# Gated edge message passing, node update and normalised graph convolution

A Trainium2 kernel in raw Bass, and a series of changes to it. Each change is traced through the code, then its result is given.

The edges are handled in 98 groups of 1024, two groups to a turn, over two passes of 49 turns. In the first pass GpSimd gathers source rows, TensorE transposes them and multiplies by the first-layer weights, ScalarE applies Gelu and the Tanh gate, and VectorE forms the gated values. TensorE then reduces each group with one-hot matrices into an 80-node window, which VectorE adds to `acc1`. Node blocks of 128 follow the groups with a lag: `block1a` and `block1b` compute the update, the norms and the table for the second pass, which gathers from that table, sums into `acc2` and writes the output. Group buffers come in pairs indexed by u, each engine runs its own program, and semaphore counts are the ordering between engines.

## The inputs

The reference program's inputs, by name, type and shape:

~~~text
x: float32 [6250, 96]
src: int32 [100000]
dst: int32 [100000]
edge_attr_32: float32 [100000, 32]
edge_weight: float32 [100000]
L0_gnn_mW1: float32 [128, 96]
L0_gnn_mb1: float32 [96]
L0_gnn_mW2: float32 [96, 96]
L0_gnn_mb2: float32 [96]
L0_gnn_gW1: float32 [128, 96]
L0_gnn_gb1: float32 [96]
L0_gnn_gW2: float32 [96, 1]
L0_gnn_gb2: float32 [1]
L0_gnn_uW1: float32 [192, 96]
L0_gnn_ub1: float32 [96]
L0_gnn_uW2: float32 [96, 96]
L0_gnn_ub2: float32 [96]
L0_gnn_ln_g: float32 [96]
L0_gnn_ln_b: float32 [96]
L1_gnn_W: float32 [96, 96]
L1_gnn_b: float32 [96]
~~~

## The kernel

This version passes the check below.

~~~python
import concourse.bass as bass
from concourse import mybir
from contextlib import ExitStack
P = 128
N, E = 6250, 100000
ND, ED = 96, 32
TG = 8
GE = TG * P
TURNS = -(-E // (2 * GE))
NG = 2 * TURNS
NT = NG * TG
NB = -(-N // P)
NP = NB * P
W = 80
NW = -(-NP // W)
AW = NP + 2 * W
VC = ND + 2
HC = 2 * ND
LAG = 2
SQUASH_AFTER = 1
EPS = 1e-5
ROOT_SEED = float(0x5F3759DF)
assert ND + ED == P and NB == TURNS
def gnn_kernel(nc, t, out):
    fp32, i32, bf16 = mybir.dt.float32, mybir.dt.int32, mybir.dt.bfloat16
    ALU = mybir.AluOpType
    ACT = mybir.ActivationFunctionType
    AX = mybir.AxisListType.X
    ds = bass.ds
    x1s_table = nc.dram_tensor("x1s_table", [NP, ND], fp32, kind="Internal").ap()
    ctx = ExitStack()
    with ctx:
        def sb(name, shape, dt=fp32):
            return ctx.enter_context(nc.sbuf_tensor(name, shape, dt))
        def sem(name):
            return ctx.enter_context(nc.semaphore(name))
        ident = sb("ident", [P, P])
        before = sb("before", [P, NG])
        ones = sb("ones", [P, P])
        ones_b = sb("ones_b", [P, P], bf16)
        iota_w = sb("iota_w", [P, W])
        iota_i = sb("iota_i", [P, W], i32)
        win_i = sb("win_i", [P, NW], i32)
        win_off = sb("win_off", [P, NW])
        due_i = sb("due_i", [P, 1], i32)
        due = sb("due", [P, 1])
        pick_w = sb("pick_w", [P, 1])
        w1 = sb("w1", [P, HC])
        b1 = sb("b1", [3, 2, HC])
        b1_rest = sb("b1_rest", [3, 2, HC])
        b1_part = sb("b1_part", [3, 2, HC])
        b1_sum = sb("b1_sum", [3, 2, HC])
        b1_hi = sb("b1_hi", [3, 2, HC], bf16)
        b1_split = sb("b1_split", [P, 2, HC], bf16)
        gw2 = sb("gw2", [P, ND])
        gb2 = sb("gb2", [P, 1])
        half_gb2 = sb("half_gb2", [P, 1])
        mw2 = sb("mw2", [ND + 1, ND])
        uw1x = sb("uw1x", [ND + 1, ND])
        uw1a = sb("uw1a", [ND, ND])
        uw2 = sb("uw2", [ND + 1, ND])
        w_gcn = sb("w_gcn", [ND, ND])
        ln_g = sb("ln_g", [P, ND])
        ln_b = sb("ln_b", [P, ND])
        b_gcn = sb("b_gcn", [P, ND])
        dst_rows = sb("dst_rows", [NG, GE], i32)
        lo = sb("lo", [NG, 1])
        hi = sb("hi", [NG, 1])
        reach = sb("reach", [NG, 1])
        crossed = sb("crossed", [NG, NW])
        extra = sb("extra", [NG, 1])
        spread = sb("spread", [NG, 3 * NG + 1])
        lo_all = sb("lo_all", [P, NG])
        steer = sb("steer", [1, 3 * NG + 1], i32)
        dst_i = sb("dst_i", [P, NT], i32)
        dst_rel = sb("dst_rel", [P, NT])
        weight = sb("weight", [P, NT])
        x_t = sb("x_t", [ND + 1, NP])
        x_nat = sb("x_nat", [P, NB, ND])
        x1b = sb("x1b", [P, NB, ND])
        dinv = sb("dinv", [P, NB])
        acc1 = sb("acc1", [VC, AW])
        acc2 = sb("acc2", [ND, AW])
        idx = [sb(f"idx{u}", [P, TG], i32) for u in range(2)]
        rows = [sb(f"rows{u}", [P, TG, ND]) for u in range(2)]
        feat = [sb(f"feat{u}", [P, GE]) for u in range(2)]
        hid = [sb(f"hid{u}", [P, TG, HC]) for u in range(2)]
        vals = [sb(f"vals{u}", [P, TG, VC]) for u in range(2)]
        hot = [sb(f"hot{u}", [P, TG, W]) for u in range(2)]
        logit = [sb(f"logit{u}", [P, TG]) for u in range(2)]
        squash = [sb(f"squash{u}", [P, TG]) for u in range(2)]
        prod = sb("prod", [P, TG, ND])
        far_rel = sb("far_rel", [P, TG])
        far_hot = sb("far_hot", [P, TG, W])
        agg_t = sb("agg_t", [ND, P])
        upd_t = sb("upd_t", [ND + 1, P])
        wsum = sb("wsum", [P, P])
        h = sb("h", [P, ND])
        h_g = sb("h_g", [P, ND])
        h2 = sb("h2", [P, ND])
        h2_c = sb("h2_c", [P, ND])
        xs = sb("xs", [P, ND])
        y = sb("y", [P, ND])
        stats = sb("stats", [P, 2, 6])
        mv = sb("mv", [P, 2, 2])
        rin = sb("rin", [P, 3])
        root = sb("root", [P, 3])
        step = sb("step", [P, 3])
        deg = sb("deg", [P, 1])
        def psum(name):
            return ctx.enter_context(nc.psum_tensor(name, [P, 512], fp32))
        ps_xt = [psum(f"ps_xt{k}") for k in range(2)]
        ps_hid = [psum(f"ps_hid{k}") for k in range(2)]
        ps_win = [psum(f"ps_win{k}") for k in range(2)]
        ps_bt = psum("ps_bt")
        ps_bn = psum("ps_bn")
        s_win_in = sem("s_win_in")
        s_dst = sem("s_dst")
        s_w1 = sem("s_w1")
        s_wts = sem("s_wts")
        s_nodes = sem("s_nodes")
        s_const = sem("s_const")
        s_fill = sem("s_fill")
        s_chain = sem("s_chain")
        s_spread = sem("s_spread")
        s_bcast = sem("s_bcast")
        s_steer = sem("s_steer")
        s_bias = sem("s_bias")
        s_idx = [sem(f"s_idx{u}") for u in range(2)]
        s_edge = [sem(f"s_edge{u}") for u in range(2)]
        s_rows = [sem(f"s_rows{u}") for u in range(2)]
        s_xt = sem("s_xt")
        s_feat = sem("s_feat")
        s_pre = sem("s_pre")
        s_gelu = sem("s_gelu")
        s_logit = sem("s_logit")
        s_squash = sem("s_squash")
        s_vals = sem("s_vals")
        s_win = sem("s_win")
        s_acc = sem("s_acc")
        s_far_hot = sem("s_far_hot")
        s_far_win = sem("s_far_win")
        s_wsum = sem("s_wsum")
        s_agg = sem("s_agg")
        s_aggc = sem("s_aggc")
        s_upre = sem("s_upre")
        s_ugelu = sem("s_ugelu")
        s_upd = sem("s_upd")
        s_updr = sem("s_updr")
        s_xs = sem("s_xs")
        s_xst = sem("s_xst")
        s_xstc = sem("s_xstc")
        s_xsw = sem("s_xsw")
        s_idx2 = [sem(f"s_idx2{u}") for u in range(2)]
        s_rows2 = [sem(f"s_rows2{u}") for u in range(2)]
        s_hot2 = sem("s_hot2")
        s_win2 = [sem(f"s_win2{u}") for u in range(2)]
        s_acc2 = sem("s_acc2")
        s_far_hot2 = sem("s_far_hot2")
        s_far_win2 = sem("s_far_win2")
        s_sum2 = sem("s_sum2")
        s_fin = sem("s_fin")
        s_finr = sem("s_finr")
        s_y = sem("s_y")
        s_out = sem("s_out")
        def at(eng, place):
            return place if isinstance(place, int) else eng.snap(place)
        def wait(eng, s, count):
            if not isinstance(count, int) or count > 0:
                eng.wait_ge(s, count)
        def run_pass(eng, step_fn, block_a=None, block_b=None, lag_b=LAG + 1, close=None, finish=None):
            def first_part(b):
                if block_a is not None:
                    block_a(b)
            def second_part(b):
                if block_b is not None:
                    block_b(b)
            def turn(i, easy):
                if not (isinstance(i, int) and i == 0):
                    step_fn(i, 0, easy)
                step_fn(i, 1, easy)
                if easy and not (isinstance(i, int) and i < lag_b):
                    second_part(i - lag_b)
                if easy and not (isinstance(i, int) and i < LAG):
                    first_part(i - LAG)
            step_fn(0, 0, True)
            eng.wait_ge(s_steer, 1)
            hard = eng.value_load(steer[0:1, 3 * NG:3 * NG + 1], min_val=0, max_val=NG * NW)
            with eng.If(hard < 1):
                for i in range(lag_b):
                    turn(i, True)
                with eng.Fori(lag_b, TURNS) as i:
                    turn(i, True)
                if close is not None:
                    close(True)
                for b in range(TURNS - lag_b, NB - LAG - 1):
                    second_part(b)
                for b in range(NB - LAG, NB):
                    first_part(b)
                    second_part(b - 1)
                second_part(NB - 1)
                if finish is not None:
                    finish()
            with eng.Else():
                turn(0, False)
                with eng.Fori(1, TURNS) as i:
                    turn(i, False)
                if close is not None:
                    close(False)
                if block_a is not None:
                    first_part(0)
                    with eng.Fori(1, NB) as b:
                        first_part(b)
                        second_part(b - 1)
                    second_part(NB - 1)
                    if finish is not None:
                        finish()
        src_view = t["src_t"].rearrange("p (g c) -> p g c", g=NG)
        edge_view = t["edge_t"].rearrange("f (g c) -> f g c", g=NG)
        x1s_view = x1s_table.rearrange("(b p) c -> p b c", p=P)
        out_view = out.rearrange("(b p) c -> p b c", p=P)
        def flat(ap):
            return ap.rearrange("p a b -> p (a b)")
        WTS = [(w1[:, 0:ND], t["mW1"]), (w1[:, ND:HC], t["gW1"]),
               (b1[:, 0, 0:ND], t["mb1_3"]), (b1[:, 0, ND:HC], t["gb1_3"]),
               (b1[:, 1, 0:ND], t["mb1_3"]), (b1[:, 1, ND:HC], t["gb1_3"]),
               (gw2[:, :], t["gW2"]), (gb2[:, :], t["gb2"]),
               (mw2[0:ND, :], t["mW2"]), (mw2[ND:ND + 1, :], t["mb2"]),
               (uw1x[0:ND, :], t["uW1"][0:ND, :]), (uw1x[ND:ND + 1, :], t["ub1"]),
               (uw1a[:, :], t["uW1"][ND:HC, :]),
               (uw2[0:ND, :], t["uW2"]), (uw2[ND:ND + 1, :], t["ub2"]),
               (w_gcn[:, :], t["W"]), (ln_g[:, :], t["ln_g"]), (ln_b[:, :], t["ln_b"]),
               (b_gcn[:, :], t["b"])]
        N_W1 = 6
        W1_LANDED, WTS_LANDED = 16 * N_W1, 16 * (len(WTS) - N_W1)
        block = ctx.enter_context(nc.Block())
        @block.sync
        def _(sp):
            def load_idx(i, u):
                g = at(sp, 2 * i + u)
                wait(sp, s_xt, 2 * g - 2)
                sp.dma_start(idx[u][:, :], src_view[:, ds(g, 1), :].rearrange("p o c -> p (o c)")).then_inc(s_idx[u], 16)
            def load_edges(i, u):
                g = at(sp, 2 * i + u)
                wait(sp, s_gelu, 4 * g - 4)
                sp.dma_start(feat[u][ND:P, :], edge_view[:, ds(g, 1), :].rearrange("p o c -> p (o c)")).then_inc(s_edge[u], 16)
            def load1(i, u, easy):
                if isinstance(i, int) and i == 0:
                    return
                load_idx(i, u)
                load_edges(i, u)
            load_idx(0, 0)
            load_idx(0, 1)
            sp.dma_start(dst_rows[:, :], t["dst_rows"]).then_inc(s_win_in, 16)
            load_edges(0, 0)
            for dst, src in WTS[:N_W1]:
                sp.dma_start(dst, src).then_inc(s_w1, 16)
            sp.dma_start(dst_i[:, :], t["dst_t"]).then_inc(s_dst, 16)
            sp.dma_start(weight[:, :], t["weight_t"]).then_inc(s_dst, 16)
            for dst, src in WTS[N_W1:]:
                sp.dma_start(dst, src).then_inc(s_wts, 16)
            load_edges(0, 1)
            sp.dma_start(x_t[:, :], t["x_t"]).then_inc(s_nodes, 16)
            sp.dma_start(x_nat[:, :, :], t["x_nat"].rearrange("(b p) c -> p b c", p=P)).then_inc(s_nodes, 16)
            run_pass(sp, load1)
            def load2(i, u, easy):
                g = at(sp, 2 * i + u)
                if isinstance(i, int) and i == 0:
                    sp.wait_ge(s_xt, 2 * (NG - 1 + u))
                wait(sp, s_win2[u], i)
                sp.dma_start(idx[u][:, :], src_view[:, ds(g, 1), :].rearrange("p o c -> p (o c)")).then_inc(s_idx2[u], 16)
            run_pass(sp, load2)
        @block.gpsimd
        def _(pool):
            def gathers(landed, u, table, place, idx_sem, rows_sem, known):
                pool.wait_ge(*known)
                pool.wait_ge(idx_sem[u], landed)
                for k in range(TG):
                    nc.gpsimd.indirect_dma_start(
                        out=place[u][:, k, :], out_offset=None, in_=table,
                        in_offset=bass.IndirectOffsetOnAxis(ap=idx[u][:, k:k + 1], axis=0)).then_inc(rows_sem[u], 16)
            def const(ins):
                ins.then_inc(s_const, 1)
                return 1
            n_const = 0
            gathers(16, 0, t["x_nat"], rows, s_idx, s_rows, (s_idx[0], 16))
            n_const += const(nc.gpsimd.memset(ident[:, :], 0.0))
            n_const += const(nc.gpsimd.memset(ones[:, :], 1.0))
            n_const += const(nc.gpsimd.memset(ones_b[:, :], 1.0))
            n_const += const(nc.gpsimd.iota(iota_i[:, :], [[1, W]], base=0, channel_multiplier=0))
            n_const += const(nc.gpsimd.iota(win_i[:, :], [[W, NW]], base=0, channel_multiplier=0))
            n_const += const(nc.gpsimd.iota(due_i[:, :], [[0, 1]], base=-P * (LAG - 1), channel_multiplier=P // 2))
            pool.wait_ge(s_const, n_const)
            n_const += const(nc.gpsimd.affine_select(out=ident[:, :], in_=ident[:, :], compare_op=ALU.not_equal, fill=1.0,
                                                     base=0, pattern=[[-1, P]], channel_multiplier=1))
            n_const += const(nc.gpsimd.affine_select(out=before[:, :], in_=ones[:, 0:NG], compare_op=ALU.is_gt, fill=0.0,
                                                     base=0, pattern=[[1, NG]], channel_multiplier=-1))
            n_const += const(nc.gpsimd.affine_select(out=pick_w[:, :], in_=ones[:, 0:1], compare_op=ALU.is_gt, fill=0.0,
                                                     base=-ND, pattern=[[0, 1]], channel_multiplier=1))
            assert n_const == N_CONST
            gathers(16, 1, t["x_nat"], rows, s_idx, s_rows, (s_idx[1], 16))
            with pool.Fori(32, 16 * TURNS + 1, 16) as landed:
                for u in range(2):
                    gathers(landed, u, t["x_nat"], rows, s_idx, s_rows, (s_idx[u], 16))
            pool.wait_ge(s_xsw, 16 * NB)
            with pool.Fori(16, 16 * TURNS + 1, 16) as landed:
                for u in range(2):
                    gathers(landed, u, x1s_table, rows, s_idx2, s_rows2, (s_xsw, 16 * NB))
        @block.tensor
        def _(pe):
            pe.wait_ge(s_const, N_CONST)
            pe.wait_ge(s_spread, 1)
            nc.tensor.matmul(ps_bn[:, 0:3 * NG + 1], ones[0:NG, :], spread[:, :], start=True, stop=True).then_inc(s_bcast, 1)
            def window(g, u, easy, lhs, rws, acc_sem, win_sem, far_hot_sem, far_win_sem):
                wait(pe, acc_sem, g - 1)
                for k in range(TG):
                    mm = nc.tensor.matmul(ps_win[u][0:rws, 0:W], lhs[u][:, k, :], hot[u][:, k, :],
                                          start=(k == 0), stop=(k == TG - 1))
                mm.then_inc(win_sem, 1)
                if easy:
                    return
                more = pe.value_load(steer[0:1, ds(NG + g, 1)], min_val=0, max_val=NW - 1)
                with pe.If(more > 0):
                    done = pe.value_load(steer[0:1, ds(2 * NG + g, 1)], min_val=0, max_val=NW * NG)
                    with pe.Fori(1, more + 1) as w:
                        pe.wait_ge(far_hot_sem, done + w)
                        for k in range(TG):
                            mm = nc.tensor.matmul(ps_win[u][0:rws, 0:W], lhs[u][:, k, :], far_hot[:, k, :],
                                                  start=(k == 0), stop=(k == TG - 1))
                        mm.then_inc(far_win_sem, 1)
            def window1(g, u, easy):
                pe.wait_ge(s_vals, g + 1)
                window(g, u, easy, vals, VC, s_acc, s_win, s_far_hot, s_far_win)
            def step1(i, u, easy):
                g = 2 * i + u
                pe.wait_ge(s_rows[u], 16 * TG * (i + 1))
                for k in range(TG):
                    if k % (TG // 2) == 0:
                        wait(pe, s_feat, 2 * g - 1 + k // (TG // 2))
                    mm = nc.tensor.transpose(ps_xt[k // 4][0:ND, P * (k % 4):P * (k % 4 + 1)], rows[u][:, k, :], ident[:, :])
                    if k % 4 == 3:
                        mm.then_inc(s_xt, 1)
                for j in range(TG // 2):
                    if j == 0:
                        if isinstance(g, int) and g == 0:
                            pe.wait_ge(s_w1, W1_LANDED)
                            pe.wait_ge(s_bias, 1)
                        pe.wait_ge(s_edge[u], 16 * (i + 1))
                    if j % 2 == 0:
                        pe.wait_ge(s_feat, 2 * g + j // 2 + 1)
                    wait(pe, s_gelu, 4 * g + j - 1)
                    nc.tensor.matmul(ps_hid[j % 2][:, 0:2 * HC], ones_b[:, :], flat(b1_split[:, :, :]), start=True, stop=False)
                    for q in range(2):
                        k = 2 * j + q
                        mm = nc.tensor.matmul(ps_hid[j % 2][:, HC * q:HC * (q + 1)], feat[u][:, P * k:P * (k + 1)], w1[:, :],
                                              start=False, stop=(q == 1))
                    mm.then_inc(s_pre, 1)
                if not (isinstance(g, int) and g == 0):
                    window1(g - 1, 1 - u, easy)
            def close1(easy):
                window1(NG - 1, 1, easy)
            def block1a(b):
                if isinstance(b, int) and b >= NB - LAG:
                    pe.wait_ge(s_acc, NG)
                else:
                    pe.wait_ge(s_acc, 2 * b + 2 * LAG)
                if isinstance(b, int) and b == 0:
                    pe.wait_ge(s_wts, WTS_LANDED)
                    pe.wait_ge(s_nodes, 32)
                    pe.wait_ge(s_fill, 1)
                wait(pe, s_xstc, b - 1)
                nc.tensor.matmul(ps_bt[0:ND, 0:P], mw2[:, :], acc1[0:ND + 1, ds(P * b, P)], start=True, stop=True).then_inc(s_agg, 1)
                pe.wait_ge(s_aggc, b + 1)
                nc.tensor.matmul(ps_bt[0:ND, P:2 * P], uw1x[:, :], x_t[:, ds(P * b, P)], start=True, stop=False)
                nc.tensor.matmul(ps_bt[0:ND, P:2 * P], uw1a[:, :], agg_t[:, :], start=False, stop=True).then_inc(s_upre, 1)
                wait(pe, s_updr, b)
                pe.wait_ge(s_wsum, b + 1)
                nc.tensor.matmul(ps_bn[:, ND:ND + 1], wsum[ND:VC, :], pick_w[ND:VC, :], start=True, stop=True)
                pe.wait_ge(s_ugelu, b + 1)
                nc.tensor.matmul(ps_bn[:, 0:ND], upd_t[:, :], uw2[:, :], start=True, stop=True).then_inc(s_upd, 1)
            def block1b(b):
                wait(pe, s_xstc, b)
                pe.wait_ge(s_xs, b + 1)
                nc.tensor.transpose(ps_bt[0:ND, 2 * P:3 * P], xs[:, :], ident[:, :]).then_inc(s_xst, 1)
            run_pass(pe, step1, block1a, block1b, LAG + 2, close=close1)
            def step2(i, u, easy):
                g = 2 * i + u
                pe.wait_ge(s_rows2[u], 16 * TG * (i + 1))
                pe.wait_ge(s_hot2, g + 1)
                window(g, u, easy, rows, ND, s_acc2, s_win2[u], s_far_hot2, s_far_win2)
            def block2(b):
                pe.wait_ge(s_sum2, b + 1)
                wait(pe, s_finr, b)
                nc.tensor.matmul(ps_bn[:, 0:ND], agg_t[:, :], w_gcn[:, :], start=True, stop=True).then_inc(s_fin, 1)
            run_pass(pe, step2, block2)
        @block.scalar
        def _(act):
            def step1(i, u, easy):
                g = 2 * i + u
                for m in range(2):
                    act.wait_ge(s_xt, 2 * g + m + 1)
                    nc.scalar.activation(feat[u][0:ND, 4 * P * m:4 * P * (m + 1)], ps_xt[m][0:ND, :], ACT.Copy).then_inc(s_feat, 1)
                wait(act, s_vals, g - 1)
                for j in range(TG // 2):
                    act.wait_ge(s_pre, 4 * g + j + 1)
                    nc.scalar.activation(flat(hid[u][:, 2 * j:2 * j + 2, :]), ps_hid[j % 2][:, 0:2 * HC], ACT.Gelu).then_inc(s_gelu, 1)
                    if j == SQUASH_AFTER and not (isinstance(g, int) and g == 0):
                        squash1(g - 1, 1 - u)
            def squash1(g, u):
                act.wait_ge(s_logit, g + 1)
                nc.scalar.activation(squash[u][:, :], logit[u][:, :], ACT.Tanh, bias=half_gb2[:, :], scale=0.5).then_inc(s_squash, 1)
            def close1(easy):
                squash1(NG - 1, 1)
            def block1a(b):
                wait(act, s_upd, b)
                act.wait_ge(s_agg, b + 1)
                nc.scalar.activation(agg_t[:, :], ps_bt[0:ND, 0:P], ACT.Copy).then_inc(s_aggc, 1)
                nc.scalar.activation(wsum[ND:VC, :], acc1[ND:VC, ds(P * b, P)], ACT.Copy).then_inc(s_wsum, 1)
                act.wait_ge(s_upre, b + 1)
                nc.scalar.activation(upd_t[0:ND, :], ps_bt[0:ND, P:2 * P], ACT.Gelu).then_inc(s_ugelu, 1)
            def block1b(b):
                b = at(act, b)
                act.wait_ge(s_xs, b + 1)
                act.dma_start(x1s_view[:, ds(b, 1), :], xs[:, :].rearrange("p (o c) -> p o c", o=1)).then_inc(s_xsw, 16)
                act.wait_ge(s_xst, b + 1)
                nc.scalar.activation(acc2[:, ds(P * b, P)], ps_bt[0:ND, 2 * P:3 * P], ACT.Copy).then_inc(s_xstc, 1)
            run_pass(act, step1, block1a, block1b, LAG + 2, close=close1)
            def step2(i, u, easy):
                pass
            def block2(b):
                if isinstance(b, int) and b >= NB - LAG:
                    act.wait_ge(s_acc2, NG)
                else:
                    act.wait_ge(s_acc2, 2 * b + 2 * LAG)
                wait(act, s_fin, b)
                nc.scalar.activation(agg_t[:, :], acc2[:, ds(P * b, P)], ACT.Copy).then_inc(s_sum2, 1)
            def block2b(b):
                b = at(act, b)
                act.wait_ge(s_y, b + 1)
                act.dma_start(out_view[:, ds(b, 1), :], y[:, :].rearrange("p (o c) -> p o c", o=1)).then_inc(s_out, 16)
            run_pass(act, step2, block2, block2b)
            act.wait_ge(s_out, 16 * NB)
        @block.vector
        def _(dve):
            nc.vector.memset(b1_split[:, :, :], 0.0)
            nc.vector.memset(acc2[:, NP:AW], 0.0)
            nc.vector.memset(rin[:, :], 1.0)
            nc.vector.memset(upd_t[ND:ND + 1, :], 1.0).then_inc(s_fill, 1)
            chain = [0]
            def link(ins):
                chain[0] += 1
                ins.then_inc(s_chain, 1)
                dve.wait_ge(s_chain, chain[0])
            dve.wait_ge(s_win_in, 16)
            nc.vector.tensor_reduce(lo[:, :], dst_rows[:, :], AX, ALU.min)
            link(nc.vector.tensor_reduce(hi[:, :], dst_rows[:, :], AX, ALU.max))
            link(nc.vector.tensor_tensor(reach[:, :], hi[:, :], lo[:, :], ALU.subtract))
            dve.wait_ge(s_const, N_CONST)
            nc.vector.tensor_copy(iota_w[:, :], iota_i[:, :])
            nc.vector.tensor_copy(due[:, :], due_i[:, :])
            link(nc.vector.tensor_copy(win_off[:, :], win_i[:, :]))
            link(nc.vector.tensor_scalar(crossed[:, 1:NW], win_off[0:NG, 1:NW], reach[:, :], None, ALU.is_le))
            link(nc.vector.tensor_reduce(extra[:, :], crossed[:, 1:NW], AX, ALU.add))
            nc.vector.tensor_scalar(spread[:, 0:NG], ident[0:NG, 0:NG], lo[:, :], None, ALU.mult)
            nc.vector.tensor_scalar(spread[:, NG:2 * NG], ident[0:NG, 0:NG], extra[:, :], None, ALU.mult)
            nc.vector.scalar_tensor_tensor(spread[:, 3 * NG:3 * NG + 1], lo[:, :], due[0:NG, :], extra[:, :],
                                           ALU.is_lt, ALU.add)
            nc.vector.tensor_scalar(spread[:, 2 * NG:3 * NG], before[0:NG, :], extra[:, :], None, ALU.mult).then_inc(s_spread, 1)
            dve.wait_ge(s_bcast, 1)
            nc.vector.tensor_copy(steer[0:1, :], ps_bn[0:1, 0:3 * NG + 1])
            link(nc.vector.tensor_copy(lo_all[:, :], ps_bn[:, 0:NG]))
            dve.wait_ge(s_dst, 32)
            link(nc.vector.tensor_tensor(dst_rel[:, :].rearrange("p (g k) -> p g k", k=TG),
                                         dst_i[:, :].rearrange("p (g k) -> p g k", k=TG),
                                         lo_all[:, :].rearrange("p (g o) -> p g o", o=1).to_broadcast([P, NG, TG]),
                                         ALU.subtract))
            dve.wait_ge(s_w1, W1_LANDED)
            rest = b1
            for k in range(3):
                link(nc.vector.tensor_copy(b1_hi[:, :, :], rest[:, :, :]))
                link(nc.vector.tensor_scalar(b1_part[:, :, :], b1_hi[:, :, :], ident[0:3, k:k + 1], None, ALU.mult))
                if k == 0:
                    link(nc.vector.tensor_copy(b1_sum[:, :, :], b1_part[:, :, :]))
                else:
                    link(nc.vector.tensor_tensor(b1_sum[:, :, :], b1_sum[:, :, :], b1_part[:, :, :], ALU.add))
                link(nc.vector.tensor_tensor(b1_rest[:, :, :], rest[:, :, :], b1_hi[:, :, :], ALU.subtract))
                rest = b1_rest
            link(nc.vector.tensor_copy(b1_split[0:3, :, :], b1_sum[:, :, :]))
            nc.vector.memset(step[:, 0:1], 0.0).then_inc(s_bias, 1)
            dve.wait_ge(s_wts, WTS_LANDED)
            link(nc.vector.tensor_scalar(half_gb2[:, :], gb2[:, :], 0.5, None, ALU.mult))
            nc.vector.memset(step[:, 1:2], 0.0).then_inc(s_steer, 1)
            nc.vector.memset(acc1[:, :], 0.0)
            def over_window(ap):
                return ap.rearrange("p (k o) -> p k o", o=1).to_broadcast([P, TG, W])
            def one_hot(place, rel):
                return nc.vector.tensor_tensor(
                    place[:, :, :], over_window(rel),
                    iota_w[:, :].rearrange("p (o w) -> p o w", o=1).to_broadcast([P, TG, W]), ALU.is_equal)
            def weigh_hot(place, g):
                return nc.vector.tensor_tensor(place[:, :, :], place[:, :, :], over_window(weight[:, ds(TG * g, TG)]), ALU.mult)
            def take_window(acc, rws, g, u, easy, win_sem, win_count, acc_sem, far_hot_sem, far_win_sem, weigh):
                first_node = dve.value_load(steer[0:1, ds(g, 1)], min_val=0, max_val=NP - 1)
                nc.vector.drain()
                dve.wait_ge(win_sem, win_count)
                added = nc.vector.tensor_tensor(acc[0:rws, ds(first_node, W)], acc[0:rws, ds(first_node, W)],
                                                ps_win[u][0:rws, 0:W], ALU.add)
                if easy:
                    added.then_inc(acc_sem, 1)
                    return
                more = dve.value_load(steer[0:1, ds(NG + g, 1)], min_val=0, max_val=NW - 1)
                with dve.If(more > 0):
                    done = dve.value_load(steer[0:1, ds(2 * NG + g, 1)], min_val=0, max_val=NW * NG)
                    with dve.Fori(1, more + 1) as w:
                        nc.vector.drain()
                        nc.vector.tensor_scalar(far_rel[:, :], dst_rel[:, ds(TG * g, TG)], win_off[:, ds(w, 1)], None,
                                                ALU.subtract)
                        nc.vector.drain()
                        if weigh:
                            one_hot(far_hot, far_rel[:, :])
                            nc.vector.drain()
                            weigh_hot(far_hot, g).then_inc(far_hot_sem, 1)
                        else:
                            one_hot(far_hot, far_rel[:, :]).then_inc(far_hot_sem, 1)
                        dve.wait_ge(far_win_sem, done + w)
                        node = nc.s_assert_within(dve.snap(first_node + w * W), 0, AW - W)
                        nc.vector.tensor_tensor(acc[0:rws, ds(node, W)], acc[0:rws, ds(node, W)],
                                                ps_win[u][0:rws, 0:W], ALU.add)
                nc.vector.drain()
                nc.vector.memset(far_rel[:, 0:1], 0.0).then_inc(acc_sem, 1)
            def rsqrt(a, z):
                v, r, s = rin[:, a:z], root[:, a:z], step[:, a:z]
                nc.vector.drain()
                nc.vector.tensor_scalar(s.bitcast(i32), v.bitcast(i32), 1, None, ALU.logical_shift_right)
                nc.vector.drain()
                nc.vector.tensor_scalar(r.bitcast(i32), s.bitcast(i32), -1.0, ROOT_SEED, ALU.mult, ALU.add)
                for _ in range(3):
                    nc.vector.drain()
                    nc.vector.scalar_tensor_tensor(s, r, -0.5, r, ALU.mult, ALU.mult)
                    nc.vector.drain()
                    nc.vector.tensor_tensor(s, s, v, ALU.mult)
                    nc.vector.drain()
                    nc.vector.scalar_tensor_tensor(r, s, 1.5, r, ALU.add, ALU.mult)
                nc.vector.drain()
            def window1(g, u, easy):
                take_window(acc1, VC, g, u, easy, s_win, g + 1, s_acc, s_far_hot, s_far_win, False)
            def gate1(g, u):
                dve.wait_ge(s_squash, g + 1)
                nc.vector.tensor_scalar(vals[u][:, :, ND:ND + 1], squash[u][:, :].rearrange("p (k o) -> p k o", o=1),
                                        0.5, 0.5, ALU.mult, ALU.add)
                nc.vector.drain()
                nc.vector.tensor_tensor(vals[u][:, :, 0:ND], hid[u][:, :, 0:ND],
                                        vals[u][:, :, ND:ND + 1].to_broadcast([P, TG, ND]), ALU.mult).then_inc(s_vals, 1)
            def step1(i, u, easy):
                g = 2 * i + u
                if not (isinstance(g, int) and g < 2):
                    window1(g - 2, u, easy)
                one_hot(hot[u], dst_rel[:, ds(TG * g, TG)])
                nc.vector.tensor_copy(vals[u][:, :, ND + 1:VC], weight[:, ds(TG * g, TG)].rearrange("p (k o) -> p k o", o=1))
                if not (isinstance(g, int) and g == 0):
                    gate1(g - 1, 1 - u)
                dve.wait_ge(s_gelu, 4 * g + 4)
                nc.vector.tensor_tensor(prod[:, :, :], hid[u][:, :, ND:HC],
                                        gw2[:, :].rearrange("p (o c) -> p o c", o=1).to_broadcast([P, TG, ND]), ALU.mult)
                nc.vector.drain()
                nc.vector.tensor_reduce(logit[u][:, :], prod[:, :, :], AX, ALU.add).then_inc(s_logit, 1)
            def close1(easy):
                window1(NG - 2, 0, easy)
                gate1(NG - 1, 1)
                window1(NG - 1, 1, easy)
            def block1(b, first, second):
                here, last = ds(b, 1), ds(b - 1, 1)
                row = lambda a, where: a[:, where, :].rearrange("p o c -> p (o c)")
                nc.vector.drain()
                if second:
                    nc.vector.bn_stats(stats[:, 1, :], h2[:, :])
                if first:
                    if isinstance(b, int) and b == 0:
                        dve.wait_ge(s_nodes, 32)
                    dve.wait_ge(s_upd, b + 1)
                    nc.vector.tensor_tensor(h[:, :], row(x_nat, here), ps_bn[:, 0:ND], ALU.add)
                    nc.vector.tensor_scalar(deg[:, :], ps_bn[:, ND:ND + 1], 1.0, 0.0, ALU.add, ALU.is_gt)
                    nc.vector.tensor_scalar(rin[:, 2:3], ps_bn[:, ND:ND + 1], 1.0, 1e-30, ALU.add, ALU.max).then_inc(s_updr, 1)
                    nc.vector.tensor_tensor(row(x1b, here), row(x_nat, here), ln_b[:, :], ALU.add)
                    nc.vector.drain()
                    nc.vector.bn_stats(stats[:, 0, :], h[:, :])
                nc.vector.drain()
                if first:
                    nc.vector.bn_aggr(mv[:, 0, :], stats[:, 0, :])
                if second:
                    nc.vector.bn_aggr(mv[:, 1, :], stats[:, 1, :])
                nc.vector.drain()
                lo_col, hi_col = (0 if first else 1), (2 if second else 1)
                nc.vector.tensor_scalar(rin[:, lo_col:hi_col].rearrange("p (k o) -> p k o", o=1),
                                        mv[:, lo_col:hi_col, 1:2], EPS, None, ALU.add)
                if first:
                    nc.vector.scalar_tensor_tensor(h_g[:, :], h[:, :], mv[:, 0, 0:1], ln_g[:, :], ALU.subtract, ALU.mult)
                if second:
                    nc.vector.tensor_scalar(h2_c[:, :], h2[:, :], mv[:, 1, 0:1], None, ALU.subtract)
                rsqrt(lo_col, 3 if first else 2)
                if second:
                    wait(dve, s_xst, b - 1)
                    wait(dve, s_xsw, 16 * b - 16)
                    nc.vector.tensor_scalar(xs[:, :], h2_c[:, :], root[:, 1:2], dinv[:, last], ALU.mult,
                                            ALU.mult).then_inc(s_xs, 1)
                    nc.vector.scalar_tensor_tensor(row(x1b, last), h2_c[:, :], root[:, 1:2], b_gcn[:, :], ALU.mult, ALU.add)
                if first:
                    nc.vector.tensor_tensor(dinv[:, here], root[:, 2:3], deg[:, :], ALU.mult)
                    nc.vector.scalar_tensor_tensor(h2[:, :], h_g[:, :], root[:, 0:1], row(x1b, here), ALU.mult, ALU.add)
            def block1a(b):
                block1(b, True, not (isinstance(b, int) and b == 0))
            def finish1():
                block1(NB, False, True)
            run_pass(dve, step1, block1a, close=close1, finish=finish1)
            dve.wait_ge(s_xstc, NB)
            def step2(i, u, easy):
                g = 2 * i + u
                one_hot(hot[u], dst_rel[:, ds(TG * g, TG)])
                nc.vector.drain()
                weigh_hot(hot[u], g).then_inc(s_hot2, 1)
                if not (isinstance(g, int) and g == 0):
                    take_window(acc2, ND, g - 1, 1 - u, easy, s_win2[1 - u], i + u, s_acc2, s_far_hot2, s_far_win2, True)
            def close2(easy):
                take_window(acc2, ND, NG - 1, 1, easy, s_win2[1], TURNS, s_acc2, s_far_hot2, s_far_win2, True)
            def block2(b):
                here = ds(b, 1)
                nc.vector.drain()
                dve.wait_ge(s_fin, b + 1)
                nc.vector.scalar_tensor_tensor(h[:, :], ps_bn[:, 0:ND], dinv[:, here], x1b[:, here, :].rearrange("p o c -> p (o c)"),
                                               ALU.mult, ALU.add).then_inc(s_finr, 1)
                nc.vector.drain()
                nc.vector.bn_stats(stats[:, 0, :], h[:, :])
                nc.vector.drain()
                nc.vector.bn_aggr(mv[:, 0, :], stats[:, 0, :])
                nc.vector.drain()
                nc.vector.tensor_scalar(rin[:, 0:1], mv[:, 0, 1:2], EPS, None, ALU.add)
                rsqrt(0, 1)
                wait(dve, s_out, 16 * b)
                nc.vector.tensor_scalar(y[:, :], h[:, :], mv[:, 0, 0:1], root[:, 0:1], ALU.subtract, ALU.mult).then_inc(s_y, 1)
            run_pass(dve, step2, block2, close=close2)
N_CONST = 9
def kernel(**inputs):
    import numpy as np
    import concourse.bacc as bacc
    from concourse import mybir as mb
    from concourse.bass_utils import run_bass_kernel_spmd
    a = {k.replace("L0_gnn_", "").replace("L1_gnn_", ""): np.asarray(v) for k, v in inputs.items()}
    EPAD = NT * P
    def by_tile(v, fill):
        full = np.full((EPAD,), fill, v.dtype)
        full[:E] = v
        return full.reshape(NT, P).T
    x = np.zeros((NP, ND), np.float32)
    x[:N] = a["x"]
    edge = np.zeros((EPAD, ED), np.float32)
    edge[:E] = a["edge_attr_32"]
    dst = np.full((EPAD,), N, np.int32)
    dst[:E] = a["dst"]
    rep = lambda v, n=P: np.broadcast_to(v.reshape(1, -1), (n, v.size))
    arrays = {
        "x_t": np.concatenate([x.T, np.ones((1, NP), np.float32)]),
        "x_nat": x,
        "src_t": by_tile(a["src"].astype(np.int32), 0),
        "dst_t": by_tile(a["dst"].astype(np.int32), N),
        "dst_rows": dst.reshape(NG, GE),
        "weight_t": by_tile(a["edge_weight"], 0),
        "edge_t": edge.T,
        "mW1": a["mW1"], "gW1": a["gW1"], "mb1_3": rep(a["mb1"], 3), "gb1_3": rep(a["gb1"], 3),
        "gW2": rep(a["gW2"]), "gb2": rep(a["gb2"]),
        "mW2": a["mW2"], "mb2": a["mb2"].reshape(1, ND),
        "uW1": a["uW1"], "ub1": a["ub1"].reshape(1, ND), "uW2": a["uW2"], "ub2": a["ub2"].reshape(1, ND),
        "W": a["W"], "ln_g": rep(a["ln_g"]), "ln_b": rep(a["ln_b"]), "b": rep(a["b"]),
    }
    arrays = {f"in_{k}": np.ascontiguousarray(v) for k, v in arrays.items()}
    nc = bacc.Bacc("TRN2", target_bir_lowering=False, num_devices=1)
    t = {k[3:]: nc.dram_tensor(k, v.shape, mb.dt.from_np(v.dtype), kind="ExternalInput").ap() for k, v in arrays.items()}
    out = nc.dram_tensor("out_nodes", (NP, ND), mb.dt.float32, kind="ExternalOutput").ap()
    gnn_kernel(nc, t, out)
    r = run_bass_kernel_spmd(nc, [arrays], core_ids=[0])
    return r.results[0]["out_nodes"][:N]
~~~

## The check

Each version is built for the chip and then run in the instruction-level simulator with its race detector on. The run must end, and the outputs must be finite and agree with the reference within bounds. A version can fail by a data race (a PSUM bank conflict among them), a semaphore race, a deadlock, NaN or inf, wrong values, a read of memory that it has not written, or a refusal by the build. The simulator fills memory that was never written with NaN and refuses most reads of bytes that still belong to an earlier tile.

## Change 1, to the kernel above

~~~diff
--- before.py
+++ after.py
@@ -17,7 +17,6 @@
 VC = ND + 2
 HC = 2 * ND
 LAG = 2
-SQUASH_AFTER = 1
 EPS = 1e-5
 ROOT_SEED = float(0x5F3759DF)
 assert ND + ED == P and NB == TURNS
@@ -168,7 +167,7 @@
         def wait(eng, s, count):
             if not isinstance(count, int) or count > 0:
                 eng.wait_ge(s, count)
-        def run_pass(eng, step_fn, block_a=None, block_b=None, lag_b=LAG + 1, close=None, finish=None):
+        def run_pass(eng, step_fn, block_a=None, block_b=None, lag_b=LAG + 1, after=None, close=None, finish=None):
             def first_part(b):
                 if block_a is not None:
                     block_a(b)
@@ -176,15 +175,14 @@
                 if block_b is not None:
                     block_b(b)
             def turn(i, easy):
-                if not (isinstance(i, int) and i == 0):
-                    step_fn(i, 0, easy)
-                step_fn(i, 1, easy)
+                step_fn(i, 0, easy)
                 if easy and not (isinstance(i, int) and i < lag_b):
                     second_part(i - lag_b)
+                step_fn(i, 1, easy)
                 if easy and not (isinstance(i, int) and i < LAG):
                     first_part(i - LAG)
-            step_fn(0, 0, True)
-            eng.wait_ge(s_steer, 1)
+                if after is not None:
+                    after(i)
             hard = eng.value_load(steer[0:1, 3 * NG:3 * NG + 1], min_val=0, max_val=NG * NW)
             with eng.If(hard < 1):
                 for i in range(lag_b):
@@ -262,6 +260,7 @@
             load_edges(0, 1)
             sp.dma_start(x_t[:, :], t["x_t"]).then_inc(s_nodes, 16)
             sp.dma_start(x_nat[:, :, :], t["x_nat"].rearrange("(b p) c -> p b c", p=P)).then_inc(s_nodes, 16)
+            sp.wait_ge(s_steer, 1)
             run_pass(sp, load1)
             def load2(i, u, easy):
                 g = at(sp, 2 * i + u)
@@ -311,6 +310,9 @@
             pe.wait_ge(s_const, N_CONST)
             pe.wait_ge(s_spread, 1)
             nc.tensor.matmul(ps_bn[:, 0:3 * NG + 1], ones[0:NG, :], spread[:, :], start=True, stop=True).then_inc(s_bcast, 1)
+            pe.wait_ge(s_w1, W1_LANDED)
+            pe.wait_ge(s_bias, 1)
+            pe.wait_ge(s_steer, 1)
             def window(g, u, easy, lhs, rws, acc_sem, win_sem, far_hot_sem, far_win_sem):
                 wait(pe, acc_sem, g - 1)
                 for k in range(TG):
@@ -342,9 +344,6 @@
                         mm.then_inc(s_xt, 1)
                 for j in range(TG // 2):
                     if j == 0:
-                        if isinstance(g, int) and g == 0:
-                            pe.wait_ge(s_w1, W1_LANDED)
-                            pe.wait_ge(s_bias, 1)
                         pe.wait_ge(s_edge[u], 16 * (i + 1))
                     if j % 2 == 0:
                         pe.wait_ge(s_feat, 2 * g + j // 2 + 1)
@@ -395,6 +394,7 @@
             run_pass(pe, step2, block2)
         @block.scalar
         def _(act):
+            act.wait_ge(s_steer, 1)
             def step1(i, u, easy):
                 g = 2 * i + u
                 for m in range(2):
@@ -404,13 +404,13 @@
                 for j in range(TG // 2):
                     act.wait_ge(s_pre, 4 * g + j + 1)
                     nc.scalar.activation(flat(hid[u][:, 2 * j:2 * j + 2, :]), ps_hid[j % 2][:, 0:2 * HC], ACT.Gelu).then_inc(s_gelu, 1)
-                    if j == SQUASH_AFTER and not (isinstance(g, int) and g == 0):
-                        squash1(g - 1, 1 - u)
+                if u == 0:
+                    squash1(g, u)
+            def after1(i):
+                squash1(2 * i + 1, 1)
             def squash1(g, u):
                 act.wait_ge(s_logit, g + 1)
                 nc.scalar.activation(squash[u][:, :], logit[u][:, :], ACT.Tanh, bias=half_gb2[:, :], scale=0.5).then_inc(s_squash, 1)
-            def close1(easy):
-                squash1(NG - 1, 1)
             def block1a(b):
                 wait(act, s_upd, b)
                 act.wait_ge(s_agg, b + 1)
@@ -424,7 +424,7 @@
                 act.dma_start(x1s_view[:, ds(b, 1), :], xs[:, :].rearrange("p (o c) -> p o c", o=1)).then_inc(s_xsw, 16)
                 act.wait_ge(s_xst, b + 1)
                 nc.scalar.activation(acc2[:, ds(P * b, P)], ps_bt[0:ND, 2 * P:3 * P], ACT.Copy).then_inc(s_xstc, 1)
-            run_pass(act, step1, block1a, block1b, LAG + 2, close=close1)
+            run_pass(act, step1, block1a, block1b, LAG + 2, after=after1)
             def step2(i, u, easy):
                 pass
             def block2(b):
~~~

The change moves the `s_steer` wait out of `run_pass`, runs every group's step inside `turn`, with `second_part` between the two steps, and has ScalarE issue `squash1` for each group in its own turn, partly through `after1`. Two things are to be checked: whether every engine's `value_load` of `steer` follows its write, and whether `squash1`, `gate1` and the block parts wait on each other without a cycle.

VectorE fills the table with `nc.vector.tensor_copy(steer[0:1, :], ps_bn[0:1, 0:3 * NG + 1])`. Several `link` waits on `s_chain`, then the memset that increments `s_steer`, lie between that copy and VectorE's own `value_load`. SyncE, TensorE and ScalarE each wait on `s_steer` before their first `run_pass`, and GpSimd never calls it. By then SyncE has issued every load VectorE needs and TensorE the broadcast matmul, so the increment arrives.

In turn i ScalarE runs step 2i with its `squash1`, `block1b(i-4)`, step 2i+1, `block1a(i-2)`, then `squash1` for 2i+1. VectorE's step 2i+1 gates only group 2i; group 2i+1 is gated in step 2i+2.

TensorE's `block1a(i-2)` needs `s_acc` 2i, and window 2i-1 is added at the head of VectorE's step 2i+1. It needs `s_xstc` i-3, whose last copy is ScalarE's `block1b(i-4)`, earlier in that turn. `xs` and `s_updr` come from VectorE's turn i-1. None of these waits needs `squash1` of 2i+1, and `after1(48)` serves `close1`.

Verdict: it passes the check.

Result: the version passed the check.

## Change 2, on top of change 1

~~~diff
--- before.py
+++ after.py
@@ -542,32 +542,25 @@
                     nc.vector.drain()
                     nc.vector.scalar_tensor_tensor(r, s, 1.5, r, ALU.add, ALU.mult)
                 nc.vector.drain()
-            def window1(g, u, easy):
-                take_window(acc1, VC, g, u, easy, s_win, g + 1, s_acc, s_far_hot, s_far_win, False)
-            def gate1(g, u):
+            def step1(i, u, easy):
+                g = 2 * i + u
+                one_hot(hot[u], dst_rel[:, ds(TG * g, TG)])
+                nc.vector.tensor_copy(vals[u][:, :, ND + 1:VC], weight[:, ds(TG * g, TG)].rearrange("p (k o) -> p k o", o=1))
+                dve.wait_ge(s_gelu, 4 * g + 4)
+                nc.vector.tensor_tensor(prod[:, :, :], hid[u][:, :, ND:HC],
+                                        gw2[:, :].rearrange("p (o c) -> p o c", o=1).to_broadcast([P, TG, ND]), ALU.mult)
+                nc.vector.drain()
+                nc.vector.tensor_reduce(logit[u][:, :], prod[:, :, :], AX, ALU.add).then_inc(s_logit, 1)
+                if not (isinstance(g, int) and g == 0):
+                    take_window(acc1, VC, g - 1, 1 - u, easy, s_win, g, s_acc, s_far_hot, s_far_win, False)
                 dve.wait_ge(s_squash, g + 1)
                 nc.vector.tensor_scalar(vals[u][:, :, ND:ND + 1], squash[u][:, :].rearrange("p (k o) -> p k o", o=1),
                                         0.5, 0.5, ALU.mult, ALU.add)
                 nc.vector.drain()
                 nc.vector.tensor_tensor(vals[u][:, :, 0:ND], hid[u][:, :, 0:ND],
                                         vals[u][:, :, ND:ND + 1].to_broadcast([P, TG, ND]), ALU.mult).then_inc(s_vals, 1)
-            def step1(i, u, easy):
-                g = 2 * i + u
-                if not (isinstance(g, int) and g < 2):
-                    window1(g - 2, u, easy)
-                one_hot(hot[u], dst_rel[:, ds(TG * g, TG)])
-                nc.vector.tensor_copy(vals[u][:, :, ND + 1:VC], weight[:, ds(TG * g, TG)].rearrange("p (k o) -> p k o", o=1))
-                if not (isinstance(g, int) and g == 0):
-                    gate1(g - 1, 1 - u)
-                dve.wait_ge(s_gelu, 4 * g + 4)
-                nc.vector.tensor_tensor(prod[:, :, :], hid[u][:, :, ND:HC],
-                                        gw2[:, :].rearrange("p (o c) -> p o c", o=1).to_broadcast([P, TG, ND]), ALU.mult)
-                nc.vector.drain()
-                nc.vector.tensor_reduce(logit[u][:, :], prod[:, :, :], AX, ALU.add).then_inc(s_logit, 1)
             def close1(easy):
-                window1(NG - 2, 0, easy)
-                gate1(NG - 1, 1)
-                window1(NG - 1, 1, easy)
+                take_window(acc1, VC, NG - 1, 1, easy, s_win, NG, s_acc, s_far_hot, s_far_win, False)
             def block1(b, first, second):
                 here, last = ds(b, 1), ds(b - 1, 1)
                 row = lambda a, where: a[:, where, :].rearrange("p o c -> p (o c)")
~~~

The change rewrites VectorE's `step1` so that one call computes group g's logits, adds window g-1 to `acc1`, and then gates group g, leaving `close1` only the last window. Two things are to be checked: whether `hot[u]` and `vals[u]` are rewritten only after the window matmuls that read them, and whether the `s_squash` wait for g+1 can be met while ScalarE runs `block1a` before `after1`.

Step g on VectorE begins by writing `hot[u]` and a column of `vals[u]`, last read by TensorE's window g-2. Step g-1 called `take_window` for g-2 with win_count g-1, and `dve.wait_ge(win_sem, win_count)` passes only when window g-2's last matmul has raised `s_win` to g-1. On the hard path every extra window is also awaited through `far_win_sem` before step g-1 goes on. The rewrite in step g therefore comes after all of those reads.

In step 2i+1 VectorE raises `s_logit` to 2i+2, adds window 2i, then waits for `s_squash` 2i+2. Window 2i needs `s_vals` 2i+1, given in step 2i. ScalarE supplies the squash in `after1(i)`, behind `block1a(i-2)`. TensorE's `block1a(i-2)` needs `s_acc` 2i, reached when step 2i added window 2i-1; `s_updr` i-2, from VectorE's turn i-1; and `s_xstc` i-3, from ScalarE's `block1b(i-4)` between its two steps. All are available while VectorE waits, so ScalarE reaches `after1`. For step 2i the `squash1` closes ScalarE's own step 2i, with no block part before it in that turn.

Verdict: it passes the check.

Result: the version passed the check.

## Change 3, to the kernel above

~~~diff
--- before.py
+++ after.py
@@ -368,7 +368,6 @@
                     pe.wait_ge(s_wts, WTS_LANDED)
                     pe.wait_ge(s_nodes, 32)
                     pe.wait_ge(s_fill, 1)
-                wait(pe, s_xstc, b - 1)
                 nc.tensor.matmul(ps_bt[0:ND, 0:P], mw2[:, :], acc1[0:ND + 1, ds(P * b, P)], start=True, stop=True).then_inc(s_agg, 1)
                 pe.wait_ge(s_aggc, b + 1)
                 nc.tensor.matmul(ps_bt[0:ND, P:2 * P], uw1x[:, :], x_t[:, ds(P * b, P)], start=True, stop=False)
@@ -395,6 +394,7 @@
             run_pass(pe, step2, block2)
         @block.scalar
         def _(act):
+            act.wait_ge(s_steer, 1)
             def step1(i, u, easy):
                 g = 2 * i + u
                 for m in range(2):
~~~

The change removes TensorE's wait on `s_xstc` from `block1a` and adds a wait on `s_steer` at the start of the ScalarE program. Two things are to be checked: whether the producers of `s_steer` need nothing from ScalarE first, and whether `block1a`'s first matmul into `ps_bt` stays ordered against ScalarE's copy of that bank's transpose columns in `block1b`.

`s_steer` is raised by VectorE's `nc.vector.memset(step[:, 1:2], 0.0)`, behind waits on `s_win_in`, `s_const`, `s_bcast`, `s_dst`, `s_w1` and `s_wts`. Those come from SyncE loads, GpSimd constants and TensorE's first matmul. SyncE's initial loads skip their `s_xt` and `s_gelu` waits because the counts are zero or negative. Nothing here needs ScalarE, so its new wait ends.

In turn 4 TensorE runs `block1b(0)`, a transpose into `ps_bt[0:ND, 2 * P:3 * P]` that raises `s_xst` to 1, and then `block1a(2)`. That asks for `s_acc` 8, already met: window 8, just before, needed `s_vals` 9, and VectorE's step 9 adds window 7 before gating group 8. TensorE therefore goes straight from the transpose to the matmul into `ps_bt[0:ND, 0:P]`.

ScalarE's last wait before its copy to `acc2` is for `s_xst` 1, so the copy is ordered after the transpose and neither before nor after that matmul. Both touch partitions 0-95 of one 2 KiB bank. The Trainium skill's page "PSUM — Partial Sum Buffer" makes this a collision even for disjoint columns.

Verdict: it fails with a data race.

Result: the version failed with a data race.

~~~text
PsumBankConflict: PSUM bank conflict (core 0): Activation READ(ps_bt) and the earlier PE WRITE(ps_bt) both use PSUM bank 6, partitions 0-31, and nothing orders them: the earlier instruction is PE instruction #285 and engine Activation is only synchronized with PE instructions through #284. Two engines may not access one 2048-byte PSUM bank within the same 32-partition quadrant at the same time, reads included and whether or not their bytes overlap (here partitions 0-95 on PE and 0-95 on Activation): the bank is one single-ported RAM per partition and the hardware does not arbitrate. On trn2 the NEFF runs to completion and NRT reports TRAINIUM_NC_ERROR_TYPE_PSUM_COLLISION (NRT_EXEC_COMPLETED_WITH_ERR, code 1004), a colliding read can return corrupted data and a colliding Activation or DVE write is mostly dropped; measured for every pairing of a PE write, an Activation read or write and a DVE read or write in one block, clean across quadrants and across banks. Order the two with a semaphore wait, or put them on different banks. (neuron-cc's scheduler fences such pairs, in a pass concourse does not run; Tile serializes the accesses to each PSUM bank.)
[cut]
~~~

## Change 4, on top of change 2

~~~diff
--- before.py
+++ after.py
@@ -310,9 +310,6 @@
             pe.wait_ge(s_const, N_CONST)
             pe.wait_ge(s_spread, 1)
             nc.tensor.matmul(ps_bn[:, 0:3 * NG + 1], ones[0:NG, :], spread[:, :], start=True, stop=True).then_inc(s_bcast, 1)
-            pe.wait_ge(s_w1, W1_LANDED)
-            pe.wait_ge(s_bias, 1)
-            pe.wait_ge(s_steer, 1)
             def window(g, u, easy, lhs, rws, acc_sem, win_sem, far_hot_sem, far_win_sem):
                 wait(pe, acc_sem, g - 1)
                 for k in range(TG):
~~~

The change deletes TensorE's three waits on `s_w1`, `s_bias` and `s_steer` that stood between the broadcast matmul and its first pass. Two things are to be checked: whether `step1` reads `w1` and `b1_split` only after they are complete, and whether TensorE's `value_load` of `steer` in `run_pass` comes after VectorE has written it.

The first products in `step1` read `b1_split` and then `w1`, after `pe.wait_ge(s_feat, 2 * g + j // 2 + 1)`, which is `s_feat` 1 for group 0. `s_feat` is raised by ScalarE, whose program opens with `act.wait_ge(s_steer, 1)`. VectorE raises `s_steer` only after `dve.wait_ge(s_w1, W1_LANDED)`, all 96 counts, and after the `link` on the copy into `b1_split`. Both operands are therefore complete through this chain, without a direct wait on TensorE.

In the version it starts from, `run_pass` opens with `hard = eng.value_load(steer[0:1, 3 * NG:3 * NG + 1], ...)` and holds no wait of its own. On TensorE only function definitions now stand between the broadcast matmul and that call. VectorE's copy into `steer` comes after `dve.wait_ge(s_bcast, 1)`, and that count is raised by the completion of the same matmul.

So VectorE cannot begin the copy until the matmul has finished and been signalled, while TensorE goes on to the load with nothing to wait for. TensorE reads column 294 of `steer` before anything has written it, and that value was to choose its branch.

Verdict: it reads memory that it has not written, or goes out of bounds.

Result: the version read memory that it had not written, or went out of bounds.

~~~text
RuntimeError: Attempt to read data for sbuf tensor steer (id: 43) accessed memory that's uninitialized
~~~

## Change 5, to the kernel above

~~~diff
--- before.py
+++ after.py
@@ -542,32 +542,25 @@
                     nc.vector.drain()
                     nc.vector.scalar_tensor_tensor(r, s, 1.5, r, ALU.add, ALU.mult)
                 nc.vector.drain()
-            def window1(g, u, easy):
-                take_window(acc1, VC, g, u, easy, s_win, g + 1, s_acc, s_far_hot, s_far_win, False)
-            def gate1(g, u):
+            def step1(i, u, easy):
+                g = 2 * i + u
+                one_hot(hot[u], dst_rel[:, ds(TG * g, TG)])
+                nc.vector.tensor_copy(vals[u][:, :, ND + 1:VC], weight[:, ds(TG * g, TG)].rearrange("p (k o) -> p k o", o=1))
+                dve.wait_ge(s_gelu, 4 * g + 4)
+                nc.vector.tensor_tensor(prod[:, :, :], hid[u][:, :, ND:HC],
+                                        gw2[:, :].rearrange("p (o c) -> p o c", o=1).to_broadcast([P, TG, ND]), ALU.mult)
+                nc.vector.drain()
+                nc.vector.tensor_reduce(logit[u][:, :], prod[:, :, :], AX, ALU.add).then_inc(s_logit, 1)
+                if not (isinstance(g, int) and g == 0):
+                    take_window(acc1, VC, g - 1, 1 - u, easy, s_win, g, s_acc, s_far_hot, s_far_win, False)
                 dve.wait_ge(s_squash, g + 1)
                 nc.vector.tensor_scalar(vals[u][:, :, ND:ND + 1], squash[u][:, :].rearrange("p (k o) -> p k o", o=1),
                                         0.5, 0.5, ALU.mult, ALU.add)
                 nc.vector.drain()
                 nc.vector.tensor_tensor(vals[u][:, :, 0:ND], hid[u][:, :, 0:ND],
                                         vals[u][:, :, ND:ND + 1].to_broadcast([P, TG, ND]), ALU.mult).then_inc(s_vals, 1)
-            def step1(i, u, easy):
-                g = 2 * i + u
-                if not (isinstance(g, int) and g < 2):
-                    window1(g - 2, u, easy)
-                one_hot(hot[u], dst_rel[:, ds(TG * g, TG)])
-                nc.vector.tensor_copy(vals[u][:, :, ND + 1:VC], weight[:, ds(TG * g, TG)].rearrange("p (k o) -> p k o", o=1))
-                if not (isinstance(g, int) and g == 0):
-                    gate1(g - 1, 1 - u)
-                dve.wait_ge(s_gelu, 4 * g + 4)
-                nc.vector.tensor_tensor(prod[:, :, :], hid[u][:, :, ND:HC],
-                                        gw2[:, :].rearrange("p (o c) -> p o c", o=1).to_broadcast([P, TG, ND]), ALU.mult)
-                nc.vector.drain()
-                nc.vector.tensor_reduce(logit[u][:, :], prod[:, :, :], AX, ALU.add).then_inc(s_logit, 1)
             def close1(easy):
-                window1(NG - 2, 0, easy)
-                gate1(NG - 1, 1)
-                window1(NG - 1, 1, easy)
+                take_window(acc1, VC, NG - 1, 1, easy, s_win, NG, s_acc, s_far_hot, s_far_win, False)
             def block1(b, first, second):
                 here, last = ds(b, 1), ds(b - 1, 1)
                 row = lambda a, where: a[:, where, :].rearrange("p o c -> p (o c)")
~~~

The change rewrites VectorE's `step1` to gate group g in the call that computes its logits, after adding window g-1, while ScalarE still issues `squash1` for g during step g+1 or in `close1`. Two things are to be checked: whether ScalarE and TensorE can reach that `squash1` while VectorE waits on `s_squash`, and whether `hot[u]` and `vals[u]` are rewritten only after their window matmuls finish.

VectorE's step g raises `s_logit` to g+1, adds window g-1, then waits for `s_squash` g+1. ScalarE issues that `squash1` in step g+1 after its second Gelu. Step g+1 first asks for its transposes through `s_xt`, which need nothing from VectorE, for `s_vals` g, given by VectorE's step g-1, and for `s_pre` 4(g+1)+2. TensorE reaches that count with two pairs of products, ahead of its `window1(g)`, which is the only part of that step needing `s_vals` g+1.

For g = 2i+1 the block parts of turn i lie between. `block1a(i-2)` needs `s_acc` 2i, reached in VectorE's step 2i, and `s_updr` i-2 from its turn i-1; `block1b(i-4)` needs `xs` from turn i-1 too. None needs VectorE past its wait. For group 97, `close1` on ScalarE issues the squash after `block1a(46)`, whose `s_acc` 96 came in step 96.

`hot[u]` and `vals[u]` are rewritten at the head of step g. Step g-1 ran `take_window` for g-2, whose `dve.wait_ge(win_sem, win_count)` asks `s_win` for g-1, the count raised by window g-2's last matmul. On the hard path the same call also awaits the extra windows through `far_win_sem`. The reads have ended.

Verdict: it passes the check.

Result: the version passed the check.

## Change 6, to the kernel above

~~~diff
--- before.py
+++ after.py
@@ -265,8 +265,6 @@
             run_pass(sp, load1)
             def load2(i, u, easy):
                 g = at(sp, 2 * i + u)
-                if isinstance(i, int) and i == 0:
-                    sp.wait_ge(s_xt, 2 * (NG - 1 + u))
                 wait(sp, s_win2[u], i)
                 sp.dma_start(idx[u][:, :], src_view[:, ds(g, 1), :].rearrange("p o c -> p (o c)")).then_inc(s_idx2[u], 16)
             run_pass(sp, load2)
@@ -311,6 +309,9 @@
             pe.wait_ge(s_const, N_CONST)
             pe.wait_ge(s_spread, 1)
             nc.tensor.matmul(ps_bn[:, 0:3 * NG + 1], ones[0:NG, :], spread[:, :], start=True, stop=True).then_inc(s_bcast, 1)
+            pe.wait_ge(s_w1, W1_LANDED)
+            pe.wait_ge(s_bias, 1)
+            pe.wait_ge(s_steer, 1)
             def window(g, u, easy, lhs, rws, acc_sem, win_sem, far_hot_sem, far_win_sem):
                 wait(pe, acc_sem, g - 1)
                 for k in range(TG):
~~~

The change removes SyncE's `s_xt` wait before the first two index loads of the second pass, and makes TensorE wait on `s_w1`, `s_bias` and `s_steer` right after the broadcast matmul. Two things are to be checked: whether TensorE's new waits depend on no later TensorE work, and whether `load2` overwrites `idx[u]` only after the first pass's last gathers have read it.

TensorE's new waits follow the matmul that raises `s_bcast`. `s_w1` comes from six SyncE loads with no TensorE wait before them. VectorE raises `s_bias` and `s_steer` after `s_bcast`, the constants and further loads, none of which needs a later TensorE instruction. The three waits end.

SyncE's last first-pass call is `load1(48, 1)`, group 97. `load_idx` there asks for `s_xt` 192, two per group, so groups 0 to 95 are transposed; `load_edges` asks for `s_gelu` 384, four per group, again groups 0 to 95. Then `load2(0, 0)` computes `wait(sp, s_win2[u], i)` with i = 0, which emits nothing, and SyncE issues the DMA into `idx[0]`.

Group 96 also uses `idx[0]`: GpSimd's eight gathers of turn 48 read its columns as row offsets. Their completion shows on `s_rows[0]`, and SyncE has learned of that count only through group 94, the last u = 0 group in those 96. The overwrite and the gathers are unordered, so group 96 can fetch rows for group 0's sources. `load2(0, 1)` repeats the fault on `idx[1]`, but SyncE issues it second.

Verdict: it fails with a data race.

Result: the version failed with a data race.

~~~text
RaceCondition: Single-core race (core 0)
WRITE(idx0) without proper synchronization with prior op READ(idx0) that updates s_rows0 to 6160, but this WRITE only waited on s_rows0 >= 6144. The current op is SDMA packets on HWDGE queue of SP (qSPDynamicHW) engines 0,1,2,3,4,5,6,7,8,9,10,11,12,13,14,15 (#220 on engine 0).
Prior Instruction I-358 :  PL DMACopy out=[dt.float32@rows0_set:[[768, 128], [1, 96]]] in=[dt.float32@in_x_nat_set:[[96, 6272], [1, 96]], dt.int32@idx0_set:[[8, 128], [1, 1]], R[Pool_last_index_356]] queue=qPoolDynamic mode=Copy oob_is_err=True cce_op=AluOpType.bypass single_packet=False ant_dge_precooked=False  update:S[s_rows0]+=16
[cut]
~~~
